# A change to a kernel

A Trainium2 kernel in raw Bass. Each change is traced through the code before it is run; then its result is given, and at the end why.

## The inputs

The reference program's inputs, by name, type and shape:

~~~text
L0_attn_a_x: float32 [4, 512, 128]
L0_attn_a_W: float32 [400, 128]
L0_attn_b_Wi: float32 [128, 128]
L0_attn_b_Wf: float32 [128, 128]
L0_attn_b_Wg: float32 [128, 128]
L0_attn_b_conv_i: float32 [128, 4]
L0_attn_b_conv_f: float32 [128, 4]
L0_attn_b_g_norm_weight: float32 [128]
L0_attn_b_Wo: float32 [128, 128]
L0_ffn_gate_w: float32 [8, 128]
L0_ffn_expert_bias: float32 [8]
L0_ffn_w1: float32 [8, 128, 352]
L0_ffn_w2: float32 [8, 352, 128]
L0_ffn_w3: float32 [8, 128, 352]
~~~

## The kernel

This version passes the check below. Parts that the changes do not touch are left out, as marked.

~~~python
from contextlib import ExitStack
import concourse.bass as bass
from concourse import mybir
F32 = mybir.dt.float32
BF16 = mybir.dt.bfloat16
I32 = mybir.dt.int32
U32 = mybir.dt.uint32
ALU = mybir.AluOpType
ACT = mybir.ActivationFunctionType
AX = mybir.AxisListType
ADD, SUB, MUL = ALU.add, ALU.subtract, ALU.mult
P = 128
B, T, C = 4, 512, 128
NT = B * T // P
TB = T // P
H, HS = 16, 8
VW = HS + 1
GH = 4
NG = H // GH
GROUPS = B * NG
NE, HID = 8, 352
HC = [(0, 128), (128, 128), (256, 96)]
HP = P * len(HC)
TOPK = 2
HT = NT // 2
JOBS = 23
ALL = 4 * JOBS
ROWS, OUTS = 12, 8
LN_EPS = 1e-5
LOG_EPS = 1e-7
CONV_K = 4
NEG = -1e30
OFF = [(i, j) for i in range(1, TB) for j in range(i)]
PAIR = {ij: n for n, ij in enumerate(OFF + [(j, j) for j in range(TB)])}
NOFF = len(OFF)
UNITS = 10
# ... lines 37 to 53 stand in the diff
    xs_d = [nc.dram_tensor(f"scaled_rows{m}", [HT * TOPK * P, C], F32, kind="Internal").ap() for m in range(4)]
    parts_d = nc.dram_tensor("parts", [2, 2, H, 5, HS, T], BF16, kind="Internal").ap()
    gates_d = nc.dram_tensor("gates", [B, 2, 3, H, T], BF16, kind="Internal").ap()
    yr_d = [nc.dram_tensor(f"token_out{m}", [(HT * TOPK + JOBS) * P, C], F32, kind="Internal").ap() for m in range(4)]
    with ExitStack() as ctx:
        def sb(name, shape, dt=F32):
            return ctx.enter_context(nc.sbuf_tensor(name, shape, dt))
        def sem(name):
            return ctx.enter_context(nc.semaphore(name))
        ps = ctx.enter_context(nc.psum_tensor("ps", [P, 8, 512], F32))
        ident = sb("ident", [P, P])
        identb = sb("identb", [P, P], BF16)
        tri = sb("tri", [P, P])
# ... lines 67 to 73 stand in the diff
        carry1 = sb("carry1", [P, NE, HT])
        zeros = sb("zeros", [P, C])
        mhalf = sb("mhalf", [P, HT])
        iolane = sb("iolane", [P, P])
        idhi = sb("idhi", [P, 1])
        idlo = sb("idlo", [P, TOPK, HT])
        idpad = sb("idpad", [P, JOBS])
        ebt = sb("ebt", [P, NE])
        WT = sb("WT", [P, 3 * C + H])
        gwT = sb("gwT", [P, NE])
        xt = sb("xt", [P, NT, C])
        xh = sb("xh", [P, NT, C])
        xT = sb("xT", [P, NT * P])
        xs = xT[:, :].rearrange("p (i k c) -> p i k c", i=HT, k=TOPK)
        st6 = sb("st6", [P, NT, 6])
        mv = sb("mv", [P, NT, 2])
        lnv = sb("lnv", [P, NT])
        lnr = sb("lnr", [P, NT])
        mneg = sb("mneg", [P, NT])
        shift = sb("shift", [P, NT])
        s_const = sem("s_const")
        s_x = sem("s_x")
        s_w = sem("s_w")
        s_eb = sem("s_eb")
        s_dve = sem("s_dve")
# ... lines 99 to 108 left out
        own = {"dve": (nc.vector, s_dve), "act": (nc.scalar, s_act), "pool": (nc.gpsimd, s_pool)}
        def link(ins, who="dve"):
            count[who] += 1
            engine, done = own[who]
            ins.then_inc(done, 1)
            engine.wait_ge(done, count[who])
# ... lines 115 to 117 left out
        def norm_number(n, b):
            return b if n == 0 else B + NORMS.index((n, b))
        def batch(b):
            return slice(TB * b, TB * b + TB)
        def norm_stats_half(hf):
            v = nc.vector
            t = slice(HT * hf, HT * hf + HT)
# ... lines 125 to 131 left out
        def norm_root_half(hf):
            g = nc.gpsimd
            t = slice(HT * hf, HT * hf + HT)
# ... lines 135 to 165 left out
        def norm_root(n, b):
            g = nc.gpsimd
            g.wait_ge(s_var, 2 + NORMS.index((n, b)) + 1)
            ins = g.tensor_tensor(lnr[:, batch(b)], lnv[:, batch(b)], mhalf[:, 0:TB], ALU.pow)
            if by_scalar(n, b):
                link(ins, who="pool")
                ins = g.tensor_tensor(shift[:, batch(b)], mneg[:, batch(b)], lnr[:, batch(b)], MUL)
            ins.then_inc(s_std, 1)
        def norm_apply(n, b):
            v = nc.vector
            v.wait_ge(s_xTp, norm_number(n - 1, b) + 1)
            v.wait_ge(s_std, 2 + NORMS.index((n, b)) + 1)
            for i in range(TB * b, TB * b + TB):
                v.tensor_scalar(xh[:, i, :], xt[:, i, :], mv[:, i, 0:1], lnr[:, i:i + 1], SUB, MUL).then_inc(s_norm, 1)
        def norm_scalar(b, k):
            a = nc.scalar
            a.wait_ge(s_xTp, norm_number(0, b) + 1)
            a.wait_ge(s_std, 2 + NORMS.index((1, b)) + 1)
            for i in range(TB * b + 2 * k, TB * b + 2 * k + 2):
                a.activation(xh[:, i, :], xt[:, i, :], ACT.Identity, bias=shift[:, i:i + 1], scale=lnr[:, i:i + 1]).then_inc(s_nact, 1)
        def turn_tensor(n, b, bank):
# ... lines 187 to 191 left out
            for k in range(TB):
                ins = pe.transpose(ps[:, bank, P * k:P * k + P], xh[:, TB * b + k, :], ident[:, :])
            ins.then_inc(s_xTp, 1)
        def turn_scalar(n, b, bank):
# ... lines 196 to 200 left out
            a.activation(xT[:, 512 * b:512 * b + 512], ps[:, bank, :], ACT.Copy).then_inc(s_xT, 1)
# ... lines 202 to 213 left out
        base = sb("base", [P, HT, NE])
        tiles = sb("tiles", [P, NE])
        ends = sb("ends", [P, NE])
        first = sb("first", [P, NE])
# ... lines 218 to 221 left out
        sloti = sb("sloti", [P, TOPK, HT], I32)
        jobi = sb("jobi", [P, TOPK, HT], I32)
# ... lines 224 to 228 left out
        padf = sb("padf", [P, JOBS])
        idh = sb("idh", [P, JOBS])
        id_in = sb("id_in", [P, 2, JOBS], U32)
        id_out = sb("id_out", [P, 2, JOBS], U32)
        jobf = sb("jobf", [P, JOBS])
        job_expert = sb("job_expert", [P, 2, JOBS], I32)
        room = sb("room", [P, (2 * B + B) * T])
        qk = room[:, 0:2 * B * T].rearrange("p (n b t) -> p n b t", n=2, b=B)
        gk = room[0:3 * H, 2 * B * T:3 * B * T].bitcast(BF16).rearrange("r (b n t) -> r b n t", b=B, n=2)
        w13 = room[:, 0:NE * 2 * HID].rearrange("p (e m h) -> p e m h", e=NE, m=2)
        room2 = sb("room2", [P, 2 * 3 * T])
        part = room2[:, :].bitcast(BF16).rearrange("p (a n k t) -> p a n k t", a=2, n=2, k=3)
        rest = sb("rest", [P, 2, T])
        inlane = rest[:, :, :].rearrange("p n t -> p (n t)").bitcast(BF16).rearrange("p (r l) -> p r l", r=TOPK * HT)
        tiled = sb("tiled", [P, ROWS * C])
        rows = tiled[:, :].rearrange("p (n c) -> p n c", n=ROWS)
        def gate_keys(G, r):
            own, n = slice(96, 102), T // 2
            free = xh[own, (2 + G % 2) * TB:(3 + G % 2) * TB, :].rearrange("p i c -> p (i c)")
            other = (WT[own, 0:n], keys[own, :]) if G % 2 else (tiled[own, 8 * C:8 * C + n], tiled[own, 8 * C + n:12 * C])
            return (free[:, 0:n], free[:, n:2 * n], *other)[r].bitcast(BF16)
        w2s = room2[:, 0:NE * len(HC) * C].rearrange("p (e k c) -> p e k c", e=NE, k=len(HC))
        att = ctx.enter_context(ExitStack())
        def asb(name, shape, dt=F32):
            return att.enter_context(nc.sbuf_tensor(name, shape, dt))
# ... lines 254 to 260 stand in the diff
        feps = asb("feps", [P, B])
        va = asb("va", [P, NT, H, VW])
        z = asb("z", [P, NT, H])
        az = asb("az", [P, NT, H])
        lg = asb("lg", [P, NT, H])
        Gt = asb("Gt", [P, B, TB, H])
        Ct = asb("Ct", [P, B, TB, H])
        dec = asb("dec", [P, B, NOFF, H])
        rowf = asb("rowf", [P, B, TB, H])
        vp = asb("vp", [P, 2, NOFF, H, VW])
        A = asb("A", [P, 3, 1024])
# ... lines 272 to 278 stand in the diff
        YS = asb("YS", [P, TB, H, VW])
        rn = asb("rn", [P, TB, H])
        s_wT = sem("s_wT")
        s_wTc = sem("s_wTc")
        s_qkp = sem("s_qkp")
        s_qk = sem("s_qk")
        s_vzp = sem("s_vzp")
        s_vz = sem("s_vz")
        s_l = sem("s_l")
        s_lg = sem("s_lg")
        s_gp = sem("s_gp")
        s_gt = sem("s_gt")
        s_dif = sem("s_dif")
        s_exp = sem("s_exp")
        s_gTp = sem("s_gTp")
        s_gT = sem("s_gT")
        s_g3 = sem("s_g3")
        s_mx = sem("s_mx")
        s_mxa = sem("s_mxa")
        s_fs = sem("s_fs")
        s_part = sem("s_part")
        s_gpart = sem("s_gpart")
        s_vp = sem("s_vp")
        s_store = sem("s_store")
        s_stack = [sem("s_stack0"), sem("s_stack1")]
        s_fill = sem("s_fill")
        s_keys = [sem("s_keys0"), sem("s_keys1")]
        s_zb = sem("s_zb")
        s_S = sem("s_S")
        s_A = sem("s_A")
        s_Q = sem("s_Q")
        s_D = sem("s_D")
# ... lines 311 to 316 stand in the diff
        s_Y = sem("s_Y")
        s_xa = sem("s_xa")
        BK_S, BK_D, BK_OFF, BK_DIA, BK_T = 0, 4, 5, 6, 7
        NCONST = 17
        PARTS = 9
        STACKS = 16 * 7
        STORES = 16 * 9
        def proj_sync():
            sp = nc.sync
            for b in range(B):
                sp.dma_start(xt[:, TB * b:TB * b + TB, :], x_rows[:, TB * b:TB * b + TB, :]).then_inc(s_x, 16)
            sp.dma_start(Wrows[:, :, :], W[0:3 * C, :].rearrange("(n p) c -> p n c", p=P)).then_inc(s_w, 16)
            sp.dma_start(Wgr[:, :], W[3 * C:3 * C + H, :]).then_inc(s_w, 16)
            sp.dma_start(gwr[:, :], gate_w).then_inc(s_w, 16)
            sp.dma_start(ebt[:, :], ebias.partition_broadcast(P)).then_inc(s_eb, 16)
        def fill_sync():
            sp = nc.sync
            sp.wait_ge(s_const, 4)
            for t in (QS, KS):
                rows96 = t[72:96].rearrange("p s h t -> p (s h t)").bitcast(F32).rearrange("p (n c) -> p n c", c=C)
                sp.dma_start(rows96, bc(zeros[0:24, :].unsqueeze(1), [24, rows96.shape[1], C])).then_inc(s_fill, 16)
            wide = KS[96:102].rearrange("p s h t -> p (s h t)").bitcast(F32).rearrange("p (n c) -> p n c", c=C)
            sp.dma_start(wide, bc(zeros[0:6, :].unsqueeze(1), [6, wide.shape[1], C])).then_inc(s_fill, 16)
            gates = QS[96:102].rearrange("p s h (n c) -> p (s h n) c", c=P)
            sp.dma_start(gates, bc(onesb[0:6, :].unsqueeze(1), [6, gates.shape[1], P])).then_inc(s_fill, 16)
        def keys_sync(G):
            sp, b = nc.sync, G // NG
            if G < 2:
                sp.wait_ge(s_vzp, 3 + G)
                for r in range(GH):
                    gates = gate_keys(G, r)[0:3].rearrange("p (n c) -> p n c", c=P)
                    sp.dma_start(gates, bc(onesb[0:3, :].unsqueeze(1), [3, gates.shape[1], P])).then_inc(s_keys[G], 16)
            else:
                sp.wait_ge(s_D, GH * (G - 1))
            for r in range(GH):
                sp.dma_start(gate_keys(G, r)[3:6], gates_d[b, 1, :, GH * (G % NG) + r, :]).then_inc(s_keys[G % 2], 16)
        def stack_sync(n):
            sp, b, half, slot = nc.sync, n // 2, n % 2, n % 2
            if half == 0:
                sp.wait_ge(s_part, PARTS * (b + 1))
                if b >= 2:
                    sp.wait_ge(s_stack[0], STACKS * (b - 1))
                    sp.wait_ge(s_stack[1], STACKS * (b - 1))
                for which, pieces in ((0, 3), (1, 5)):
                    for k in range(pieces):
                        sp.dma_start(parts_d[b % 2, which, :, k, :, :], part[:, b % 2, which, k % 3, :]).then_inc(s_store, 16)
                sp.wait_ge(s_gpart, b + 1)
                sp.dma_start(gates_d[b].rearrange("n k h t -> (k h) n t"), gk[:, b]).then_inc(s_store, 16)
                sp.wait_ge(s_store, STORES * (b + 1))
            if n >= 2:
                sp.wait_ge(s_S, PAIRS * 2 * (n - 1))
                sp.wait_ge(s_D, 8 * (n - 1))
            heads = slice(8 * half, 8 * half + 8)
            for k in range(3):
                sp.dma_start(QS[24 * k:24 * k + 24, slot, :, :],
                             parts_d[b % 2, 0, heads, 0:3, :, :].rearrange("h k d t -> (k d) h t")).then_inc(s_stack[slot], 16)
                sp.dma_start(KS[24 * k:24 * k + 24, slot, :, :],
                             parts_d[b % 2, 1, heads, k:k + 3, :, :].rearrange("h k d t -> (k d) h t")).then_inc(s_stack[slot], 16)
# ... lines 375 to 380 stand in the diff
                link(g.memset(t[:], v), who="pool")
            def triangle(t, op, fill, base, pattern, cm):
                g.affine_select(out=t[:], in_=t[:], compare_op=op, fill=fill, base=base,
                                pattern=pattern, channel_multiplier=cm).then_inc(s_const, 1)
            part1(ident, 0.0)
            triangle(ident, ALU.not_equal, 1.0, 0, [[-1, P]], 1)
            part1(tri, 1.0)
            triangle(tri, ALU.is_ge, 0.0, 0, [[1, P]], -1)
            g.memset(zeros[:, :], 0.0).then_inc(s_const, 1)
            g.memset(onesb[:, :], 1.0).then_inc(s_const, 1)
            g.memset(ones[:, :], 1.0).then_inc(s_const, 1)
            g.memset(va[:, :, :, HS:VW], 1.0).then_inc(s_const, 1)
            link(g.memset(mhalf[:, :], -0.5), who="pool")
            norm_root_half(0)
# ... lines 395 to 401 stand in the diff
            triangle(trib, ALU.is_ge, 0.0, -1, [[1, P]], -1)
            g.iota(iom8[:, :], [[1, NE]], base=-8, channel_multiplier=0, allow_small_or_imprecise_dtypes=True).then_inc(s_const, 1)
            g.iota(iojob[:, :], [[1, JOBS]], base=0, channel_multiplier=0, allow_small_or_imprecise_dtypes=True).then_inc(s_const, 1)
            g.iota(io128[:, :], [[P, HT]], base=0, channel_multiplier=0, allow_small_or_imprecise_dtypes=True).then_inc(s_const, 1)
            g.iota(iolane[:, :], [[1, P]], base=0, channel_multiplier=0, allow_small_or_imprecise_dtypes=True).then_inc(s_const, 1)
            g.iota(idhi[:, :], [[1, 1]], base=HT * TOPK, channel_multiplier=HT * TOPK, allow_small_or_imprecise_dtypes=True).then_inc(s_const, 1)
            g.iota(idpad[:, :], [[P, JOBS]], base=HT * TOPK * (P + 1), channel_multiplier=1, allow_small_or_imprecise_dtypes=True).then_inc(s_const, 1)
            g.iota(idlo[:, :, :], [[1, TOPK], [TOPK, HT]], base=0, channel_multiplier=0, allow_small_or_imprecise_dtypes=True).then_inc(s_const, 1)
            part1(carry1, 1.0)
            g.memset(carry1[:, :, 0:1], 0.0).then_inc(s_const, 1)
            bound_pool(1)
            for n in range(NOFF):
                decayed_pool(0, n)
        def bound_pool(hf):
            g = nc.gpsimd
            g.wait_ge(s_mx, 4 * (hf + 1))
            b2 = slice(2 * hf, 2 * hf + 2)
            g.partition_all_reduce(mxa[:, b2, :].rearrange("p b n -> p (b n)"), mx[:, b2, :].rearrange("p b n -> p (b n)"),
                                   P, bass.bass_isa.ReduceOp.max).then_inc(s_mxa, 1)
        def weights_tensor():
            pe = nc.tensor
            pe.wait_ge(s_const, 1)
            pe.wait_ge(s_w, 48)
            for n in range(3):
                pe.transpose(ps[:, 7, P * n:P * n + P], Wrows[:, n, :], ident[:, :])
            pe.transpose(ps[:, 7, 3 * P:3 * P + H], Wgr[:, :], ident[0:H, 0:H])
            pe.transpose(ps[:, 7, 3 * P + H:3 * P + H + NE], gwr[:, :], ident[0:NE, 0:NE]).then_inc(s_wT, 1)
# ... lines 429 to 432 left out
        def proj_tensor(b):
# ... lines 434 to 442 left out
            if b:
                pe.wait_ge(s_vz, 2 * b)
            for t in range(TB):
                i = TB * b + t
                ins = pe.matmul(ps[:, 4 + t // 2, 256 * (t % 2):256 * (t % 2) + C + H], xT[:, P * i:P * i + P],
                                WT[:, 2 * C:3 * C + H], start=True, stop=True)
            ins.then_inc(s_vzp, 1)
        def gates_tensor(hf):
            pe = nc.tensor
            pe.wait_ge(s_lg, hf + 1)
            pe.wait_ge(s_const, 5)
            if hf:
                pe.wait_ge(s_gt, 1)
            for o, m in ((0, tri), (HT * H, ones)):
                ins = pe.matmul(ps[:, 6, o:o + HT * H], m[:, :], lg[:, HT * hf:HT * hf + HT, :].rearrange("p t h -> p (t h)"),
# ... lines 458 to 460 left out
            pe.wait_ge(s_const, 8)
            for b in range(2 * hf, 2 * hf + 2):
# ... lines 463 to 466 left out
                for i in range(TB):
                    ins = pe.matmul(ps[0:3 * H, 7, P * i:P * i + P], G3[:, b % 2, i, :, :].rearrange("p k h -> p (k h)"), identb[:, :],
                                    start=True, stop=True)
                ins.then_inc(s_gTp, 1)
        def proj_scalar(b):
            a = nc.scalar
            if b == 0:
                a.wait_ge(s_wT, 1)
                a.activation(WT[:, :], ps[:, 7, 0:3 * C + H], ACT.Copy).then_inc(s_wTc, 1)
                a.activation(gwT[:, :], ps[:, 7, 3 * C + H:3 * C + H + NE], ACT.Copy).then_inc(s_wTc, 1)
# ... lines 477 to 481 left out
            a.wait_ge(s_const, 6)
            for t in range(0, TB, 2):
                i = TB * b + t
                src = ps[:, 4 + t // 2, :].rearrange("p (n c) -> p n c", n=2)
                for k in range(2):
                    a.activation(va[:, i + k, :, 0:HS], src[:, k, 0:C].rearrange("p (h d) -> p h d", h=H), ACT.Copy)
                a.activation(z[:, i:i + 2, :], src[:, :, C:C + H], ACT.Copy).then_inc(s_vz, 1)
        def gates_scalar(hf):
            a = nc.scalar
            t = slice(HT * hf, HT * hf + HT)
            a.wait_ge(s_vz, 4 * (hf + 1))
            link(a.activation(az[:, t], z[:, t], ACT.Abs), who="act")
            link(a.activation(az[:, t], az[:, t], ACT.Exp, scale=-1.0), who="act")
            a.activation(az[:, t], az[:, t], ACT.Ln, bias=1.0).then_inc(s_l, 1)
        def decays_scalar(hf):
            a = nc.scalar
            b2 = slice(2 * hf, 2 * hf + 2)
            a.wait_ge(s_dif, hf + 1)
            a.activation(dec[:, b2], dec[:, b2], ACT.Exp).then_inc(s_exp, 1)
            a.activation(rowf[:, b2, 1:TB, :], rowf[:, b2, 1:TB, :], ACT.Exp).then_inc(s_exp, 1)
        def gates_vector(hf):
            v = nc.vector
            t = slice(HT * hf, HT * hf + HT)
            b2 = slice(2 * hf, 2 * hf + 2)
# ... lines 506 to 508 left out
            own, whole = (ps[:, 6, o:o + HT * H].rearrange("p (b t h) -> p b t h", b=2, t=TB) for o in (0, HT * H))
            v.tensor_copy(Gt[:, b2, 0, :], own[:, :, 0])
# ... lines 511 to 513 left out
            v.tensor_tensor(Gt[:, b2, 1:TB, :], Ct[:, b2, 1:TB, :], own[:, :, 1:TB], ADD).then_inc(s_gt, 1)
# ... lines 515 to 523 left out
            for i in range(1, TB):
                v.tensor_tensor(dec[:, b2, n:n + i, :], bc(Ct[:, b2, i:i + 1, :], [P, 2, i, H]), Gt[:, b2, 0:i, :], SUB)
                n += i
            v.tensor_tensor(rowf[:, b2, 1:TB, :], Gt[:, b2, 1:TB, :], Ct[:, b2, 1:TB, :], SUB).then_inc(s_dif, 1)
        def gate_rows_vector(b):
            v = nc.vector
            v.wait_ge(s_gTp, b + 1)
            v.tensor_copy(gk[:, b, 0, :], ps[0:3 * H, 7, :]).then_inc(s_gT, 1)
# ... lines 532 to 539 left out
        def bound_scale_vector(hf):
            v = nc.vector
            b2 = slice(2 * hf, 2 * hf + 2)
# ... lines 543 to 575 left out
        def decayed_pool(b, n):
            g = nc.gpsimd
            if n == 0:
                g.wait_ge(s_exp, 2 * (b // 2) + 2)
                g.wait_ge(s_vz, 2 * b + 2)
                if b >= 2:
                    g.wait_ge(s_pv, 2 * NG * (b - 1))
            j = OFF[n][1]
            g.tensor_tensor(vp[:, b % 2, n, :, :], va[:, TB * b + j, :, :],
                            bc(dec[:, b, n, :].unsqueeze(2), [P, H, VW]), MUL).then_inc(s_vp, 1)
        AT_OFF, AT_DIA = PAIRS + 3, PAIRS + 4
        AT_TAKE_OFF, AT_TAKE_DIA = PAIRS + 2, PAIRS + 3
        AT_TURN_OFF, AT_TURN_DIA = 2 * PAIRS + 1, 2 * PAIRS + 2
        LAST = PAIRS * (GROUPS + 1) + 4
        AT_NORMAL = (8, 9, 10)
        def at(U, offset, stage):
            G, n = divmod(U - offset, PAIRS)
            if 0 <= G < GROUPS and n == 0:
                stage(G)
        def heads_of(p):
            return [PLAN[u][1] for u in (2 * p, 2 * p + 1) if PLAN[u][0] == "diag"]
        def hold_tensor(U):
            free = ((0, "turn0", None, 0), (IN_HEADS["turn0"] + 3, "turn1", s_xT, norm_number(1, 0) + 1),
                    (IN_HEADS["softmax"] + 3, "ranks", s_rd, 1), (IN_HEADS["slots"] + 3, "number", s_rk, 1),
                    (IN_HEADS["ids"] + 3, "turn2", s_id, 1), (IN_HEADS["turn2"] + 3, "turn3", s_xT, norm_number(1, 2) + 1))
            for lo, piece, done, count in free:
                if not lo <= U <= IN_HEADS.get(piece, PAIRS * GROUPS):
# ... lines 603 to 609 stand in the diff
            n, half = 2 * b + g // 2, g % 2
            slot = n % 2
            U = PAIRS * G + p
            if p == 0 and half == 0:
                pe.wait_ge(s_stack[slot], STACKS * (b + 1))
            if p == 0:
                pe.wait_ge(s_keys[G % 2], 16 * GH * (G // 2 + 2))
            if U >= 2:
                pe.wait_ge(s_A, U - 1)
            for u in (2 * p, 2 * p + 1):
                kind, r = PLAN[u]
                bank = ps[:, BK_S + 2 * (U % 2) + u % 2, :]
                def block(col, width, r, j, t0):
                    h = 4 * half + r
                    return pe.matmul(bank[:, col:col + width], KS[:, slot, h, P * j:P * j + P],
# ... lines 625 to 631 stand in the diff
                else:
                    block(0, 256, r, 1, 2 * P)
                    ins = block(256, 256, r + 1, 1, 2 * P)
            ins.then_inc(s_S, 1)
            hold_tensor(U)
            for r in heads_of(p):
                hh = GH * G + r
                if hh:
                    pe.wait_ge(s_E, hh)
# ... lines 641 to 650 stand in the diff
            pe.wait_ge(s_vp, NOFF * (b + 1))
            pe.wait_ge(s_Q, PAIRS * (G + 1))
            if G:
# ... lines 654 to 662 stand in the diff
            b, g = divmod(G, NG)
# ... lines 664 to 674 stand in the diff
            pe.wait_ge(s_Od if part2 else s_Oo, G + 1)
            bank = BK_DIA if part2 else BK_OFF
            for k in range(4) if part2 else range(3):
                ins = pe.transpose(ps[:, bank, P * k:P * k + P], OT[:, (3 if part2 else 0) + k, :], ident[:, :])
            ins.then_inc(s_OT, 1)
        def heads_tensor():
            pe = nc.tensor
            pe.wait_ge(s_gT, B)
            pe.wait_ge(s_vz, 2 * B)
            pe.wait_ge(s_zb, 2)
            pe.wait_ge(s_fill, 64)
            pe.wait_ge(s_const, 8)
            for U in range(LAST):
                if U < PAIRS * GROUPS:
                    scores_tensor(*divmod(U, PAIRS))
                at(U, AT_OFF, off_sums_tensor)
                at(U, AT_DIA, diagonal_sums_tensor)
                at(U, AT_TURN_OFF, lambda G: turn_sums_tensor(G, False))
                at(U, AT_TURN_DIA, lambda G: turn_sums_tensor(G, True))
                prepare_heads_tensor(U)
                if U in TAIL:
                    job_tensor(TAIL.index(U))
        def heads_vector():
            v = nc.vector
            v.wait_ge(s_vz, 2 * B)
            for k in (BK_OFF, BK_DIA):
                v.memset(ps[:, k, :], 0.0).then_inc(s_zb, 1)
            for U in range(LAST):
                if U < PAIRS * GROUPS:
                    v.wait_ge(s_S, U + 1)
# ... lines 705 to 711 stand in the diff
                b, k = divmod(U, PAIRS * NG)
                if b + 1 < B and k in (0, 3, 4, 7, 8):
                    parts_vector(b + 1, k)
                if b and k in AT_NORMAL:
                    normal_vector(b - 1, AT_NORMAL.index(k))
                prepare_heads_vector(U)
                if U in TAIL:
                    job_vector(TAIL.index(U))
        def combine_vector(G, part2):
            v = nc.vector
            b, g = divmod(G, NG)
            v.wait_ge(s_OT, 2 * G + 1 + part2)
            turned = ps[:, BK_DIA if part2 else BK_OFF, :].rearrange("p (k r c) -> p k r c", r=GH, c=32)[:, :, :, 0:VW]
            hs = slice(GH * g, GH * g + GH)
            if not part2:
                v.tensor_tensor(tmp[:], turned[:, 0:3], bc(rowf[:, b, 1:TB, hs].unsqueeze(3), [P, 3, GH, VW]), MUL).then_inc(s_Y, 1)
                return
            v.wait_ge(s_Y, 2 * G + 1)
            link(v.tensor_copy(YS[:, 0, hs, :], turned[:, 0]))
            v.tensor_tensor(YS[:, 1:TB, hs, :], turned[:, 1:4], tmp[:], ADD).then_inc(s_Y, 1)
            v.wait_ge(s_Y, 2 * G + 2)
            if g == NG - 1 and b == B - 1:
                for n in range(3):
                    normal_vector(b, n)
        def normal_vector(b, n):
            v = nc.vector
            if n == 0:
                link(v.reciprocal(rn[:, :, :], YS[:, :, :, HS]))
            if n == 1:
                link(v.tensor_tensor(YS[:, :, :, 0:HS], YS[:, :, :, 0:HS], bc(rn[:, :, :].unsqueeze(3), [P, TB, H, HS]), MUL))
            if n == 2:
                xb = xt[:, TB * b:TB * b + TB, :].rearrange("p t (h d) -> p t h d", h=H)
                v.tensor_tensor(xb, xb, YS[:, :, :, 0:HS], ADD).then_inc(s_xa, 1)
                v.wait_ge(s_xa, b + 1)
        def square_scalar(G, p):
            a = nc.scalar
            U = PAIRS * G + p
# ... lines 749 to 755 stand in the diff
            hh = GH * G + r
# ... lines 757 to 763 stand in the diff
            if G:
                a.wait_ge(s_OT, 2 * G - 1 + diagonal)
            if diagonal:
                a.activation(OT[:, 3:7, :].rearrange("p k t -> p (k t)"), ps[:, BK_DIA, :], ACT.Copy).then_inc(s_Od, 1)
            else:
                a.activation(OT[:, 0:3, :].rearrange("p k t -> p (k t)"), ps[:, BK_OFF, P:512], ACT.Copy).then_inc(s_Oo, 1)
        def heads_scalar():
            a = nc.scalar
            a.wait_ge(s_fs, 2)
            for U in range(LAST):
                prepare_heads_scalar(U, True)
                if U < PAIRS * GROUPS:
                    G, p = divmod(U, PAIRS)
                    for r in heads_of(p):
                        gate_scalar(G, r)
                    square_scalar(G, p)
                b, k = divmod(U, PAIRS * NG)
                if b + 1 < B and k in (1, 2, 5, 6):
                    parts_scalar(b + 1, k)
                at(U, AT_TAKE_OFF, lambda G: take_sums_scalar(G, False))
                at(U, AT_TAKE_DIA, lambda G: take_sums_scalar(G, True))
                prepare_heads_scalar(U, False)
                if U in TAIL:
                    job_scalar(TAIL.index(U))
        def heads_pool():
            g = nc.gpsimd
            for G in range(GROUPS):
                for r in range(GH):
                    u = PLAN.index(("diag", r))
# ... lines 793 to 799 stand in the diff
                    if 0 <= n < NOFF and G // NG + 1 < B:
                        decayed_pool(G // NG + 1, n)
        att.close()
        turned = sb("turned", [P, 2, 4, P])
        silu = sb("silu", [P, 2, HID])
        hid = sb("hid", [P, 2, HP])
        ysb = sb("ysb", [P, OUTS, C])
        win = sb("win", [P, 3, C])
        wout = sb("wout", [P, C])
        gn = sb("gn", [P, 1])
        gnh = sb("gnh", [P, 1])
        cw = sb("cw", [P, 2, CONV_K])
        yb = sb("yb", [P, 2, TB, TOPK, C])
        th = sb("th", [P, 2, T])
        fg = sb("fg", [P, 2, T])
        si = sb("si", [P, 2, T])
        sg = sb("sg", [P, 2, T])
        ui = sb("ui", [P, 2, T])
        rec = sb("rec", [P, 2, T])
        osq = sb("osq", [P, 2, T])
        og = sb("og", [P, 2, T])
        msq = sb("msq", [P, B, TB])
        rms = sb("rms", [P, B, TB])
        s_ww = sem("s_ww")
        s_lgp = sem("s_lgp")
# ... lines 825 to 867 left out
        BK_A, BK_B, BK_R, BK_Y, BK_F, BK_I, BK_X = 0, 1, 3, 4, 5, 6, 7
        TAIL = [81, 83, 85, 87]
        IN_HEADS = {'sums0': 31, 'moments0': 32, 'apply0': (34, 35), 'turn0': 37, 'sums1': 51, 'moments1': 52, 'apply1': (54, 55),
                    'turn1': 57, 'logits': 58,
                    'softmax': 59, 'exp': 60, 'top': 61, 'first': 62, 'second': 63, 'ranks': 64, 'weigh': 64, 'scale0': 65,
# ... lines 873 to 876 left out
        IN_FIRST = {'stats': 4, 'apply': 5, 'turn': 6, 'logits': 7, 'softmax': 8, 'exp': 8, 'top': 9, 'first': 10, 'second': 11,
                    'ranks': 12, 'weigh': 12, 'scale': (12, 13), 'slots': 13, 'spread': 14, 'lanes': (15, 16), 'number': 17,
                    'ids': 17, 'experts': 18, 'taps': 19}
        def later(first, scale):
            at = {'add x': (0, 1), 'stats x': (1, 2), 'apply x': (2, 3), 'turn x': (3, 4), 'project': (4, 6), 'taps': (4, 6),
# ... lines 882 to 884 left out
                  'logits': 15, 'softmax': 15, 'exp': 15, 'top': 16, 'first': 16, 'second': 17, 'ranks': 18, 'weigh': 17,
                  'scale': scale, 'slots': 18, 'spread': 19, 'lanes': (19, 20), 'number': 20, 'ids': 20, 'experts': 20,
                  'root x': (-2, -1), 'rms': (6, 8), 'root y': (8, 10)}
            return {k: tuple(n + first for n in slots) if type(slots) is tuple else slots + first for k, slots in at.items()}
# ... lines 889 to 896 left out
        def bank_x_tensor(*which):
            n = X_USES.index(which)
# ... lines 899 to 912 left out
        def weights_sync():
            sp = nc.sync
            sp.wait_ge(s_part, PARTS * B)
            sp.wait_ge(s_store, STORES * B)
# ... lines 917 to 945 left out
        def prepare_scalar(m, stage):
            a = nc.scalar
            if stage == "exp":
                a.wait_ge(s_rd, m + 1)
                a.activation(L8[:], L8[:], ACT.Exp).then_inc(s_re, 1)
# ... lines 951 to 961 left out
        def prepare_vector(m, stage):
# ... lines 963 to 970 left out
            if stage == "softmax":
                v.wait_ge(s_lgp, m + 1)
                if m == 0:
                    v.wait_ge(s_eb, 16)
                    v.wait_ge(s_const, NCONST)
# ... lines 976 to 984 left out
            for k in range(TOPK):
                if stage != ("first", "second")[k]:
# ... lines 987 to 992 left out
                if k == 0:
                    link(v.scalar_tensor_tensor(V8[:], oh[:, 0], NEG, V8[:], MUL, ADD))
# ... lines 995 to 1000 left out
            if stage == "slots":
# ... lines 1002 to 1010 left out
                link(v.tensor_tensor(first[:, :], ends[:, :], tiles[:, :], SUB))
                link(v.tensor_tensor(cumE[:], cumE[:], totE[:], SUB))
                link(v.scalar_tensor_tensor(cumE[:], bc(first[:, :].unsqueeze(2), [P, NE, HT]), float(P), cumE[:], MUL, ADD))
                v.tensor_tensor(base[:], rank, cumE[:].rearrange("p e t -> p t e"), ADD).then_inc(s_rk, 1)
                v.wait_ge(s_rk, m + 1)
            if stage == "spread":
                link(v.tensor_tensor(Q16[:], oh[:], both(base[:]), MUL))
# ... lines 1018 to 1028 left out
            for k in range(TOPK):
                if stage != f"lanes{k}":
                    continue
                half = [P, HT, P]
                v.tensor_tensor(inlane[:, HT * k:HT * k + HT, :], bc(iolane[:, :].unsqueeze(1), half),
                                bc(lane[:, k, :].unsqueeze(2), half), ALU.is_equal).then_inc(s_lane, 1)
# ... lines 1035 to 1042 left out
            if stage == "experts":
                link(v.tensor_tensor(cmpj[:], bc(iojob[:, :].unsqueeze(2), [P, JOBS, NE]), bc(ends[:, :].unsqueeze(1), [P, JOBS, NE]), ALU.is_ge))
# ... lines 1045 to 1047 left out
        VECTOR_STAGES = ("softmax", "top", "first", "second", "weigh", "slots", "spread", "spread2", "lanes0", "lanes1", "ids", "experts")
# ... lines 1049 to 1055 left out
        def prepare_heads_scalar(U, exp):
# ... lines 1057 to 1060 left out
            for b in range(3):
                if not exp and U in IN_HEADS[f"apply{b}"]:
                    norm_scalar(b, IN_HEADS[f"apply{b}"].index(U))
# ... lines 1064 to 1078 left out
        def prepare_heads_pool(hh):
            if hh in ROOTS_IN_HEADS:
                norm_root(1, ROOTS_IN_HEADS[hh])
            if hh >= FIRST_FETCH:
                gather_pool(hh - FIRST_FETCH)
# ... lines 1084 to 1089 left out
        def gather_pool(J):
# ... lines 1091 to 1095 left out
            if J == 0:
                g.wait_ge(s_store, STORES * B)
# ... lines 1098 to 1185 left out
        def job_tensor(J):
            pe = nc.tensor
            m, s = divmod(J, JOBS)
            if J == 0:
                pe.wait_ge(s_ww, 16 * 5)
                pe.wait_ge(s_A, PAIRS * GROUPS)
                pe.wait_ge(s_E, GROUPS * GH)
# ... lines 1193 to 1301 left out
        def job_vector(J):
            v = nc.vector
            m, s = divmod(J, JOBS)
            if J == 0:
                v.wait_ge(s_D, GROUPS * GH)
# ... lines 1307 to 1360 left out
        def rec_sync():
            sp = nc.sync
            sp.wait_ge(s_S, PAIRS * GROUPS)
            sp.wait_ge(s_D, GROUPS * GH)
# ... lines 1365 to 1374 left out
        def project_tensor(b):
# ... lines 1376 to 1379 left out
            for k, bank in enumerate((BK_F, BK_I)):
# ... lines 1381 to 1384 left out
                pe.matmul(ps[:, bank, :], win[:, k, :], xT[:, T * b:T * b + T], start=True, stop=True).then_inc(s_raw, 1)
            bank_x_tensor("gate", b)
            pe.matmul(ps[:, BK_X, :], win[:, 2, :], xT[:, T * b:T * b + T], start=True, stop=True).then_inc(s_raw, 1)
        def taps_scalar(b):
# ... lines 1389 to 1394 left out
            for k, (bank, to) in enumerate(((BK_F, fg), (BK_I, ui))):
                a.wait_ge(s_raw, 3 * b + k + 1)
                a.activation(to[:, b % 2, :], ps[:, bank, :], ACT.Copy, scale=cw[:, k, CONV_K - 1:CONV_K]).then_inc(s_tap, 1)
            a.wait_ge(s_raw, 3 * b + 3)
            a.activation(sg[:, b % 2, :], ps[:, BK_X, :], ACT.Silu).then_inc(s_sg, 1)
        def conv_vector(b, k):
            v = nc.vector
            bank, to, done = ((BK_F, fg, s_cf), (BK_I, ui, s_ci))[k]
            v.wait_ge(s_tap, 2 * b + k + 1)
            for d in range(1, CONV_K):
                tap = cw[:, k, CONV_K - 1 - d:CONV_K - d]
                ins = v.scalar_tensor_tensor(to[:, b % 2, d:T], ps[:, bank, 0:T - d], tap, to[:, b % 2, d:T], MUL, ADD)
# ... lines 1407 to 1437 left out
        def squares_scalar(b):
# ... lines 1439 to 1442 left out
            a.activation(osq[:, b % 2, :], rec[:, b % 2, :], ACT.Square, scale=0.5).then_inc(s_sq, 1)
# ... lines 1444 to 1482 left out
                for k in range(2):
                    if s == at["rms"][k]:
                        rms_pool(2 * m - 2 + k)
        def fetch_behind(J):
            m, s = divmod(J, JOBS)
            return (J - ROWS, max(17 + s // 2, J - 9), max(2 * JOBS - 1, J - 9), max(3 * JOBS - 3 + s // 2, J - 9))[m]
        def jobs_pool():
            fetched = ROWS
            for J in range(ALL):
                m, s = divmod(J, JOBS)
                if s == 0:
                    between_pool(m, -1)
                return_pool(J)
                between_pool(m, s)
                while fetched < ALL and J >= fetch_behind(fetched):
                    gather_pool(fetched)
                    fetched += 1
        block = ctx.enter_context(nc.Block())
        @block.sync
        def _(sp):
            proj_sync()
            fill_sync()
            sp.wait_ge(s_fill, 64)
            for n in range(2 * B):
# ... lines 1507 to 1512 stand in the diff
            back_sync(0, 0)
            back_sync(0, 1)
            scaled_sync(2)
            back_sync(0, 2)
            back_sync(0, 3)
            scaled_sync(3)
            for b in range(B):
                back_sync(1, b)
                if b % 2:
                    for b2 in (b - 1, b):
                        sp.wait_ge(s_xm, B + b2 + 1)
                        sp.dma_start(out_rows[:, batch(b2), :], xt[:, batch(b2), :]).then_inc(s_out, 16)
            sp.wait_ge(s_out, 16 * B)
        @block.gpsimd
        def _(g):
            const_pool()
            heads_pool()
            for J in range(GROUPS * GH - FIRST_FETCH, ROWS):
                gather_pool(J)
            jobs_pool()
        @block.scalar
        def _(a):
            proj_scalar(0)
            proj_scalar(1)
# ... lines 1537 to 1545 left out
        @block.tensor
# ... lines 1547 to 1558 left out
        @block.vector
# ... lines 1560 to 1584 left out
def kernel(**inputs):
# ... lines 1586 to 1595 left out
    args.append(nc.dram_tensor("out_0_dram", (B, T, C), F32, kind="ExternalOutput").ap())
# ... lines 1597 to 1599 left out
~~~

## The check

Each version is built for the chip and then run in the instruction-level simulator with its race detector on. The run must end, and the outputs must be finite and agree with the reference within bounds. A version can fail by a data race, a semaphore race, a deadlock, NaN or inf, wrong values, a read of memory that it has not written, or a refusal by the build. The simulator fills memory that was never written with NaN and refuses most reads of bytes that still belong to an earlier tile.

## Change 1, to the kernel above

~~~diff
--- before.py
+++ after.py
@@ -37,17 +37,21 @@
 PAIRS = UNITS // 2
 def unit_plan():
     plan = []
-    for r in range(0, GH, 2):
-        plan += [("diag", r), ("far", r), ("diag", r + 1), ("far", r + 1), ("mid", r)]
-    return plan
+    for r in range(GH):
+        plan += [("far", r), ("diag", r)]
+    return plan + [("mid", 0), ("mid", 2)]
 PLAN = unit_plan()
-def block_at(r, i, j):
-    if i == j:
-        return PLAN.index(("diag", r)), P * j
+HP2 = P // 2
+DIAG = 3 * P
+PAIR_COLS = [512 + DIAG] * GH + [2 * 512]
+PP_COLS = sum(PAIR_COLS)
+def unit_start(u):
+    return sum(PAIR_COLS[:u // 2]) + 512 * (u % 2)
+def block_at(i, j, r):
     if j == 1:
-        return PLAN.index(("mid", r - r % 2)), 256 * (r % 2) + P * (i - 2)
+        return unit_start(PLAN.index(("mid", r - r % 2))) + 256 * (r % 2) + P * (i - 2)
     u = PLAN.index(("far", r))
-    return (u, P * (i - 1)) if j == 0 else (u, 384)
+    return unit_start(u) + (P * (i - 1) if j == 0 else 384)
 def build(nc, x, W, Wi, Wf, Wg, conv_i, conv_f, gnw, Wo, gate_w, ebias, w1, w2, w3, out):
     x_rows = x.rearrange("b (t p) c -> p (b t) c", p=P)
     out_rows = out.rearrange("b (t p) c -> p (b t) c", p=P)
@@ -67,7 +71,7 @@
         ones = sb("ones", [P, P])
         trib = sb("trib", [P, P], BF16)
         onesb = sb("onesb", [P, P], BF16)
-        negmask = sb("negmask", [P, TB, P], BF16)
+        negmask = sb("negmask", [P, DIAG], BF16)
         iom8 = sb("iom8", [P, NE])
         iojob = sb("iojob", [P, JOBS])
         io128 = sb("io128", [P, HT])
@@ -254,7 +258,8 @@
         keys = asb("keys", [P, T // 2])
         QS = asb("QS", [102, 2, 8, T], BF16)
         KS = asb("KS", [102, 2, 8, T], BF16)
-        PP = asb("PP", [P, 2, UNITS, 512])
+        PP = asb("PP", [P, 2, PP_COLS])
+        va2 = asb("va2", [P, B, 2, H, VW])
         mx = asb("mx", [P, B, 2])
         mxa = asb("mxa", [P, B, 2])
         fs = asb("fs", [P, B])
@@ -272,7 +277,7 @@
         Wrows = A[:, 0, 0:3 * C].rearrange("p (n c) -> p n c", n=3)
         Wgr = A[0:H, 0, 3 * C:4 * C]
         gwr = A[0:NE, 0, 4 * C:5 * C]
-        E = asb("E", [P, 4, 512])
+        E = asb("E", [P, 4, DIAG])
         G3 = E[:, 0, 0:3 * TB * H].bitcast(BF16).rearrange("p (b i k h) -> p b i k h", b=2, i=TB, k=3)
         OT = asb("OT", [P, 7, P])
         tmp = asb("tmp", [P, 3, GH, VW])
@@ -311,6 +316,7 @@
         s_E = sem("s_E")
         s_PD = sem("s_PD")
         s_pv = sem("s_pv")
+        s_v2 = sem("s_v2")
         s_Oo = sem("s_Oo")
         s_Od = sem("s_Od")
         s_OT = sem("s_OT")
@@ -375,6 +381,12 @@
             sp.dma_start(QS[96:99, slot, :, :], gates_d[b, 0, :, heads, :]).then_inc(s_stack[slot], 16)
             keys_sync(2 * n)
             keys_sync(2 * n + 1)
+        def values_sync():
+            sp = nc.sync
+            sp.wait_ge(s_vz, 2 * B)
+            for b in range(B):
+                for k in range(2):
+                    sp.dma_start(va2[HP2:P, b, k], va[0:HP2, TB * b + 2 * k + 1]).then_inc(s_v2, 16)
         def const_pool():
             g = nc.gpsimd
             def part1(t, v):
@@ -395,7 +407,11 @@
             part1(identb, 0.0)
             triangle(identb, ALU.not_equal, 1.0, 0, [[-1, P]], 1)
             part1(negmask, 0.0)
-            triangle(negmask, ALU.is_ge, NEG, 0, [[0, TB], [1, P]], -1)
+            link(g.affine_select(out=negmask[:, :], in_=negmask[:, :], compare_op=ALU.is_ge, fill=NEG, base=HP2,
+                                 pattern=[[0, DIAG // HP2], [1, HP2]], channel_multiplier=-1), who="pool")
+            first = negmask[0:HP2, 2 * P:DIAG]
+            g.affine_select(out=first, in_=first, compare_op=ALU.is_ge, fill=NEG, base=0,
+                            pattern=[[0, 2], [1, HP2]], channel_multiplier=-1).then_inc(s_const, 1)
             norm_root_half(1)
             bound_pool(0)
             part1(trib, 1.0)
@@ -603,7 +619,7 @@
                     continue
                 if done is not None:
                     nc.tensor.wait_ge(done, count)
-                nc.tensor.matmul(ps[:, BK_T, :], identb[:, :], negmask[:, :, :].rearrange("p j t -> p (j t)"), start=True, stop=True)
+                nc.tensor.matmul(ps[:, BK_T, 0:DIAG], identb[:, :], negmask[:, :], start=True, stop=True)
         def scores_tensor(G, p):
             pe = nc.tensor
             b, g = divmod(G, NG)
@@ -625,7 +641,11 @@
                                      QS[:, slot, h, t0:t0 + width], start=True, stop=True)
                 if kind == "diag":
                     for j in range(TB):
-                        ins = block(P * j, P, r, j, P * j)
+                        block(HP2 * j, HP2, r, j, P * j + HP2)
+                    for j in range(TB):
+                        h = 4 * half + r
+                        ins = pe.matmul(bank[HP2 * (j % 2):HP2 * (j % 2) + HP2, 2 * P + HP2 * (j // 2):2 * P + HP2 * (j // 2) + HP2],
+                                        KS[:, slot, h, P * j:P * j + HP2], QS[:, slot, h, P * j:P * j + HP2], start=True, stop=True)
                 elif kind == "far":
                     block(0, 384, r, 0, P)
                     ins = block(384, P, r, 2, 3 * P)
@@ -641,10 +661,13 @@
                 h = 4 * half + r
                 dst = ps[:, BK_D, :]
                 for j in range(TB):
-                    pe.matmul(dst[:, P * j:P * j + P], gate_keys(G, r)[:, P * j:P * j + P], QS[96:102, slot, h, P * j:P * j + P],
-                              start=(j == 0), stop=False, skip_group_check=True)
-                pe.matmul(dst, identb[:, :], negmask[:, :, :].rearrange("p j t -> p (j t)"), start=False, stop=True,
-                          skip_group_check=True).then_inc(s_D, 1)
+                    pe.matmul(dst[:, HP2 * j:HP2 * j + HP2], gate_keys(G, r)[:, P * j:P * j + P],
+                              QS[96:102, slot, h, P * j + HP2:P * j + P], start=(j == 0), stop=False, skip_group_check=True)
+                for j in range(TB):
+                    pe.matmul(dst[HP2 * (j % 2):HP2 * (j % 2) + HP2, 2 * P + HP2 * (j // 2):2 * P + HP2 * (j // 2) + HP2],
+                              gate_keys(G, r)[:, P * j:P * j + HP2], QS[96:102, slot, h, P * j:P * j + HP2],
+                              start=False, stop=False, skip_group_check=True)
+                pe.matmul(dst[:, 0:DIAG], identb[:, :], negmask[:, :], start=False, stop=True, skip_group_check=True).then_inc(s_D, 1)
         def off_sums_tensor(G):
             pe = nc.tensor
             b, g = divmod(G, NG)
@@ -654,9 +677,9 @@
                 pe.wait_ge(s_Y, 2 * G - 1)
             for n, (i, j) in enumerate(OFF):
                 for r in range(GH):
-                    u, col = block_at(r, i, j)
+                    col = block_at(i, j, r)
                     ins = pe.matmul(ps[32 * r:32 * r + VW, BK_OFF, P * i:P * i + P], vp[:, b % 2, n, GH * g + r, :],
-                                    PP[:, G % 2, u, col:col + P], start=(n == 0), stop=False, skip_group_check=True)
+                                    PP[:, G % 2, col:col + P], start=(n == 0), stop=False, skip_group_check=True)
             ins.then_inc(s_pv, 1)
         def diagonal_sums_tensor(G):
             pe = nc.tensor
@@ -664,11 +687,20 @@
             pe.wait_ge(s_PD, GH * (G + 1))
             if G:
                 pe.wait_ge(s_Y, 2 * G)
+            if G == 0:
+                pe.wait_ge(s_v2, 32 * B)
             for j in range(TB):
                 for r in range(GH):
-                    u, col = block_at(r, j, j)
-                    ins = pe.matmul(ps[32 * r:32 * r + VW, BK_DIA, P * j:P * j + P], va[:, TB * b + j, GH * g + r, :],
-                                    PP[:, G % 2, u, col:col + P], start=(j == 0), stop=False, skip_group_check=True)
+                    col = unit_start(PLAN.index(("diag", r))) + HP2 * j
+                    pe.matmul(ps[32 * r:32 * r + VW, BK_DIA, P * j + HP2:P * j + P], va[:, TB * b + j, GH * g + r, :],
+                              PP[:, G % 2, col:col + HP2], start=(j == 0), stop=False, skip_group_check=True)
+            for j in range(TB):
+                own = slice(HP2 * (j % 2), HP2 * (j % 2) + HP2)
+                for r in range(GH):
+                    col = unit_start(PLAN.index(("diag", r))) + 2 * P + HP2 * (j // 2)
+                    values = va2[own, b, j // 2, GH * g + r, :] if j % 2 else va[own, TB * b + j, GH * g + r, :]
+                    ins = pe.matmul(ps[32 * r:32 * r + VW, BK_DIA, P * j:P * j + HP2], values,
+                                    PP[own, G % 2, col:col + HP2], start=False, stop=False, skip_group_check=True)
             ins.then_inc(s_pv, 1)
         def turn_sums_tensor(G, part2):
             pe = nc.tensor
@@ -705,7 +737,8 @@
                     if U >= 3:
                         v.wait_ge(s_Q, U - 2)
                     bank = BK_S + 2 * (U % 2)
-                    v.tensor_scalar(A[:, U % 3, :].bitcast(I32), ps[:, bank:bank + 2, :].rearrange("p k t -> p (k t)").bitcast(I32),
+                    n = PAIR_COLS[U % PAIRS]
+                    v.tensor_scalar(A[:, U % 3, 0:n].bitcast(I32), ps[:, bank:bank + 2, :].rearrange("p k t -> p (k t)")[:, 0:n].bitcast(I32),
                                     0x7fffffff, None, ALU.bitwise_and).then_inc(s_A, 1)
                 at(U, AT_TURN_OFF, lambda G: combine_vector(G, False))
                 at(U, AT_TURN_DIA, lambda G: combine_vector(G, True))
@@ -749,7 +782,8 @@
             a.wait_ge(s_A, U + 1)
             if G >= 2 and p == 0:
                 a.wait_ge(s_pv, 2 * (G - 1))
-            a.activation(PP[:, G % 2, 2 * p:2 * p + 2, :].rearrange("p k t -> p (k t)"), A[:, U % 3, :], ACT.Square,
+            at, n = unit_start(2 * p), PAIR_COLS[p]
+            a.activation(PP[:, G % 2, at:at + n], A[:, U % 3, 0:n], ACT.Square,
                          bias=feps[:, G // NG:G // NG + 1]).then_inc(s_Q, 1)
         def gate_scalar(G, r):
             a = nc.scalar
@@ -757,7 +791,7 @@
             a.wait_ge(s_D, hh + 1)
             if hh >= 4:
                 a.wait_ge(s_PD, hh - 3)
-            a.activation(E[:, hh % 4, :], ps[:, BK_D, :], ACT.Exp).then_inc(s_E, 1)
+            a.activation(E[:, hh % 4, :], ps[:, BK_D, 0:DIAG], ACT.Exp).then_inc(s_E, 1)
         def take_sums_scalar(G, diagonal):
             a = nc.scalar
             a.wait_ge(s_pv, 2 * G + 1 + diagonal)
@@ -793,7 +827,7 @@
                     hh = GH * G + r
                     g.wait_ge(s_E, hh + 1)
                     g.wait_ge(s_Q, PAIRS * G + u // 2 + 1)
-                    w = PP[:, G % 2, u, :]
+                    w = PP[:, G % 2, unit_start(u):unit_start(u) + DIAG]
                     g.tensor_tensor(w, w, E[:, hh % 4, :], MUL).then_inc(s_PD, 1)
                     prepare_heads_pool(hh)
                     n = GH * (G % NG) + r - GH - 2
@@ -1507,6 +1541,8 @@
                 if n == 2 * B - 1:
                     weights_sync()
                 stack_sync(n)
+                if n == 1:
+                    values_sync()
             scaled_sync(0)
             rec_sync()
             scaled_sync(1)
~~~

### Trace

1. Hunks in order.
   - The plan becomes far/diag ×4 then mid, mid. PAIR_COLS is [896]*4+[1024], and `block_at` now returns a flat column.
   - negmask shrinks to 384 columns, PP becomes [P,2,4608], va2 is added, E is 384 wide, and s_v2 is added.
   - `values_sync` copies va rows 0..63 to va2 rows 64..127. The mask is built by two selects.
   - The hold matmul is 384 wide. Diagonal scores and gates split into a 128×64 part and a 64×64 part, on the BK_S banks and BK_D.
   - off_sums takes flat columns. diagonal_sums is split, on BK_DIA.
   - Vector abs, ScalarE square, ScalarE exp and the pool product use the narrower ranges.
   - `values_sync` is called after `stack_sync(1)`.

2. Layout. unit_start gives 0, 512, 896, 1408, 1792, 2304, 2688, 3200, 3584, 4096. The last unit ends at 4608 = PP_COLS. Far fills 512 columns and diag 384, so A[0:896] is two adjacent ranges of the two banks. The mid pair uses all 1024. For (i,j)=(3,2), `block_at` gives far+384, where `block(384, P, r, 2, 3 * P)` wrote. For (3,1) with r=3 it gives 4096+256+128, matching the second mid block. Indices hold.

3. Are all 384 diagonal columns written before VectorE reads them? The first loop writes columns 0..255 on 128 partitions. The second writes j=0 at rows 0..63, columns 256..319; j=1 at rows 64..127, same columns; j=2 and j=3 at 320..383. Coverage is complete, and nothing accumulates there.

4. Mask. The first select keeps 64+t'-p >= 0. For columns 0..255 that is key ≤ query for the upper query half. For rows 64..127 of columns 256..383 it is t' >= p-64, also right. Rows 0..63 get the second select, t' >= p, and the `link` orders the two. s_const still rises once for negmask, reaching 8, which `pe.wait_ge(s_const, 8)` needs. The pattern counts 6×64 and 2×64 match the element counts 384 and 128. The printed lines do not show whether the builder wants equal dimensionality.

5. BK_D bits. `start=(j == 0)` on a 128-partition output clears all four quadrants of the bank. Later 64-column pieces meet clear bits and overwrite; the 64-partition pieces cover whole quadrants (0,1 or 2,3). The mask matmul then meets set bits on 0..383 and adds, as the Trainium skill's PSUM page states. Exp reads only those 384. All split gate matmuls use rows 96..101, one row tile, and the mask matmul spans all rows, row group 96 included.

6. Does `values_sync` deadlock? `stack_sync(1)` ends with keys_sync(3), which waits s_D ≥ 8. Diag units sit at 1, 3, 5, 7, so heads_of gives one head per pair 0..3. Head 7 is issued at U=8 (G=1, p=3). diagonal_sums_tensor(0) waits for s_v2 at AT_DIA = 9, after that. s_E ≥ 7 for head 7 needs head 6's exp, which needs s_PD ≥ 3; that comes from group 0. No cycle, though the margin is a single trip.

7. va2 data. The DMA waits s_vz = 8, covering all va copies. The ones column comes through s_const ≥ 6 before the ScalarE copies. Eight DMAs add 128 = 32*B, and PE waits for the full total once before the first read. For j=1 and 3, va2[.., j//2] holds tiles 4b+1 and 4b+3. Correct values, no unwritten read.

8. Space: PP −4096, E −2048, negmask −256, va2 +4608, net −1792 bytes. G3 needs 192 fp32 columns of E[:,0], within 384. The tail overlay: keys, QS and KS take 33792 bytes, then PP to 70656. The printed tail buffers through og total about 57 KiB, inside PP's end. PP's second half moves down to 52224, under osq. Values reach osq only through project_tensor, which runs behind heads_tensor on PE, so the last PP reads appear to come first. Part of the tail is left out.

9. BK_DIA bits and values. The first loop, for each r, has start at j=0, clearing quadrant r, then fills columns P*j+64..P*j+127. The second loop writes columns P*j..P*j+63 onto clear bits and overwrites. The sums are complete and numerically right if the writes land in order.

10. Does PE order suffice inside diagonal_sums? Before, every matmul here had K=128 on all rows. Now `own = slice(HP2 * (j % 2), ...)` puts both operands on rows 0..63 for j=0, rows 64..127 for j=1, then 0..63 and 64..127 again. All 16 write BK_DIA, with no wait between them; only the last increments s_pv. For r=0, the j=0 matmul writes bank 5, quadrant 0, from row tile 0. Four instructions later the j=1 matmul writes the same bank and quadrant from row tile 64.

11. Do columns 0..63 versus 128..191 save it? No. The Trainium skill's PSUM page says different row tiles may not access one PSUM bank at the same time and that software must order them. Two such TensorE writes into one bank × quadrant raise the collision even though the engine is the same. The TensorE page gives starts about 4 ns apart for matmuls in distinct tiles. Here the four-instruction gap is about 16 ns, less than 64 columns of streaming at 2.4 GHz (about 27 ns), so overlap is allowed. In-order completion does not prevent simultaneous access.

12. Other neighbours. The first loop's K=128 matmuls share rows with both tiles, so that boundary does not have disjoint row tiles. The split score matmuls use K=102, and gates use only row 96, so those banks are clear. Pool's product reads PP and E at 384 each, with s_E, s_Q and s_PD waits intact. `at` inside square_scalar is local and hides nothing used on the printed lines.

13. Weighing: arithmetic, masks, counts, space and the late `values_sync` all close. What remains is the pair of row tiles writing BK_DIA with nothing between them, first met in diagonal_sums_tensor(0) at U=9 and repeated in all 16 groups. It would surface as a PSUM bank conflict. The doubt is whether the detector follows row tiles inside one engine; if it does not, the version should pass. The forecast is a bank conflict, held with moderate confidence.

Verdict before the run: it fails with a data race (chance of passing: 45 in 100).

### Result

The version failed with a data race.

~~~text
PsumBankConflict: PSUM bank conflict (core 0): PE WRITE(ps) and the earlier PE WRITE(ps) both use PSUM bank 6, partitions 0-31, and nothing orders them: the earlier instruction is PE instruction #276 and engine PE is only synchronized with PE instructions through #230. PSUM collision: two Tensor Engine matmuls from different row tiles (stationary operands at SBUF partitions 0 and 64, tiling mode 64x32) write the same PSUM bank quadrant (partitions 0-8 and 0-8) without ordering. The PE array runs different row tiles of one tiling mode concurrently; on trn2 this is NRT error 1004 (PSUM_COLLISION) at 4 or more fp32 columns per matmul and silently wrong sums at 1-2 columns.
Prior Instruction I-3442 :  PE Matmult out=[dt.float32@ps_set+3072:[[4096, 9], [1, 64]]] in=[dt.float32@PP_set+768:[[9216, 64], [1, 64]], dt.float32@va_set:[[2304, 64], [1, 9]]] start_tensor_calc=False stop_tensor_calc=False tile_size=(64, 32) tile_position=(0, 0) 
Current Instruction I-3446 :  PE Matmult out=[dt.float32@ps_set+3200:[[4096, 9], [1, 64]]] in=[dt.float32@PP_set+590592:[[9216, 64], [1, 64]], dt.float32@va2_set+73728:[[1152, 64], [1, 9]]] start_tensor_calc=False stop_tensor_calc=False tile_size=(64, 32) tile_position=(64, 0) 
~~~

## Trying a fix

Steps 10 and 11 found it. Bank 6 is `BK_DIA`: `ps_set+3072` is j=0 and `ps_set+3200` is j=1, both r=0. I-3442 and I-3446 use row tiles 0 and 64. A completion wait can separate the even j from the odd j.

~~~diff
--- before.py
+++ after.py
@@ -318,4 +318,5 @@
         s_pv = sem("s_pv")
         s_v2 = sem("s_v2")
+        s_low = sem("s_low")
         s_Oo = sem("s_Oo")
         s_Od = sem("s_Od")
@@ -695,5 +696,5 @@
                     pe.matmul(ps[32 * r:32 * r + VW, BK_DIA, P * j + HP2:P * j + P], va[:, TB * b + j, GH * g + r, :],
                               PP[:, G % 2, col:col + HP2], start=(j == 0), stop=False, skip_group_check=True)
-            for j in range(TB):
+            for j in (0, 2, 1, 3):
                 own = slice(HP2 * (j % 2), HP2 * (j % 2) + HP2)
                 for r in range(GH):
@@ -702,4 +703,7 @@
                     ins = pe.matmul(ps[32 * r:32 * r + VW, BK_DIA, P * j:P * j + HP2], values,
                                     PP[own, G % 2, col:col + HP2], start=False, stop=False, skip_group_check=True)
+                if j == 2:
+                    ins.then_inc(s_low, 1)
+                    pe.wait_ge(s_low, G + 1)
             ins.then_inc(s_pv, 1)
         def turn_sums_tensor(G, part2):
~~~

Row tile 0 finishes j=0 and j=2 before row tile 64 starts j=1 and j=3, since the last even matmul raises `s_low` once per group and PE waits for G + 1. The wait depends only on work PE has already issued, so it cannot close a cycle. Column ranges stay disjoint, so the order leaves the sums alone. The remaining risks are one more semaphore and a fault later in the run, perhaps in the tail overlay; both look modest. Chance of passing: 85 in 100.

The patched version passed the check.

The run confirms that the completion wait on `s_low` orders the two row tiles and that `values_sync`, the masks and the narrower layout pass together; the patched version was not run on a chip. The patch cures the fault. It gives up the overlap of the even and odd lower-half blocks, and PE also waits there for the upper-half matmuls issued before them.

## Why change 1 failed

The rule that decides the case stands in the message and on the Trainium skill's PSUM page: different row tiles of one tiling mode must not write one bank and quadrant at the same time, and software has to order them. Before the change every `BK_DIA` sum used all 128 rows, so queue order was enough. The hazard is real on a chip too: the skill page measures error 1004 at four or more fp32 columns, and these matmuls write 64. This kernel itself was not run on one.

The trace in hindsight. Steps 10 and 11 decided it, with the right cause. Step 10 is false in one number: "writes bank 5, quadrant 0"; `BK_DIA` is 6 and 5 is `BK_OFF`. Step 12 says that the gates use "only row 96"; they use rows 96..101, which are one row tile, as step 5 has it. Step 8 gives the printed tail buffers as about 57 KiB; they sum to 57,128 bytes, about 56 KiB, still inside PP's end. Its overlay claim rested partly on left-out tail lines, and the patched version's pass bears it out in the simulator. The first result settles the doubt in step 13, whether the detector follows row tiles within PE. It also settles step 4's doubt about the mask pattern's dimensions, since the version was built. Step 6's finding of no deadlock holds in the patched version's run.

To carry over. When matmuls use fewer than 128 rows and their operands start at different partitions, check whether disjoint row tiles of one tiling mode write the same PSUM bank and quadrant with no wait or explicit drain between them. Disjoint columns and queue order on TensorE do not make that safe.
